# A change to a kernel

A Trainium2 kernel in Tile. Each change is traced through the code before it is run; then its result is given, and at the end why.

## The inputs

From the reference program:

~~~python
kernel_name = 'mk_gnn_preln_d1_gnn_r8_98e71b'
_drawn_inputs = setup_inputs
def setup_inputs(seed: int=0):
    np.random.seed(seed)
    _w = jnp.asarray
    def _rec_inputs():
        import jax
        import jax.numpy as jnp
        _gk = jax.random.key(seed)
        x = -0.0005121 + 1.001 * jax.random.normal(jax.random.fold_in(_gk, 1), (12500, 64), jnp.float32)
        _s = jax.random.randint(jax.random.fold_in(_gk, 2), (100000,), 0, 12500, jnp.int32)
        _d = jax.random.randint(jax.random.fold_in(_gk, 3), (100000,), 0, 12500, jnp.int32)
        _loop = jnp.arange(12500, dtype=jnp.int32)
        src = jnp.concatenate([_s, _d, _loop])
        dst = jnp.concatenate([_d, _s, _loop])
        _o = jnp.argsort(dst, stable=True)
        src = src[_o]
        dst = dst[_o]
        edge_weight1 = jax.random.uniform(jax.random.fold_in(_gk, 12), (212500, 1), jnp.float32, 0.0, 0.999999)
        return (x, src, dst, edge_weight1)
    x, src, dst, edge_weight1 = _rec_inputs()
    def _L0_gnn_setup():
        import jax, jax.numpy as jnp
        import numpy as np
        N_NODES = 6250
        N_EDGES = 100000
        NODE_NF = 64
        HIDDEN_NF = 128
        def _linear_params(key, fan_in, fan_out):
            kw, kb = jax.random.split(key)
            bound = 1.0 / np.sqrt(fan_in)
            W = jax.random.uniform(kw, (fan_in, fan_out), minval=-bound, maxval=bound, dtype=jnp.float32)
            b = jax.random.uniform(kb, (fan_out,), minval=-bound, maxval=bound, dtype=jnp.float32)
            return (W, b)
        key = jax.random.key(seed)
        ks = jax.random.split(key, 8)
        h = jax.random.normal(ks[0], (N_NODES, NODE_NF), dtype=jnp.float32)
        row = jax.random.randint(ks[1], (N_EDGES,), 0, N_NODES)
        col = jax.random.randint(ks[2], (N_EDGES,), 0, N_NODES)
        dist = jax.random.uniform(ks[3], (N_EDGES, 1), dtype=jnp.float32)
        eW1, eb1 = _linear_params(ks[4], 2 * NODE_NF + 1, HIDDEN_NF)
        eW2, eb2 = _linear_params(ks[5], HIDDEN_NF, HIDDEN_NF)
        nW1, nb1 = _linear_params(ks[6], HIDDEN_NF + NODE_NF, HIDDEN_NF)
        nW2, nb2 = _linear_params(ks[7], HIDDEN_NF, NODE_NF)
        return {'h': h, 'row': row, 'col': col, 'dist': dist, 'eW1': eW1, 'eb1': eb1, 'eW2': eW2, 'eb2': eb2, 'nW1': nW1, 'nb1': nb1, 'nW2': nW2, 'nb2': nb2}
    _L0_gnn_all = _L0_gnn_setup()
    _L0_gnn_in = {k: v for k, v in _L0_gnn_all.items() if k in ('eW1', 'eb1', 'eW2', 'eb2', 'nW1', 'nb1', 'nW2', 'nb2')}
    del _L0_gnn_all
    return {'x': x, 'src': src, 'dst': dst, 'edge_weight1': edge_weight1, 'L0_gnn_eW1': _L0_gnn_in['eW1'], 'L0_gnn_eb1': _L0_gnn_in['eb1'], 'L0_gnn_eW2': _L0_gnn_in['eW2'], 'L0_gnn_eb2': _L0_gnn_in['eb2'], 'L0_gnn_nW1': _L0_gnn_in['nW1'], 'L0_gnn_nb1': _L0_gnn_in['nb1'], 'L0_gnn_nW2': _L0_gnn_in['nW2'], 'L0_gnn_nb2': _L0_gnn_in['nb2']}
def setup_inputs(seed=0):
    import zlib
    import numpy as np
    out = dict(_drawn_inputs(seed))
    spreads = {}
    factors = {'edge_weight1': 43.543, 'L0_gnn_eb1': 2.706, 'L0_gnn_nb1': 4.602}
    for name, (base, spread) in spreads.items():
        noise = np.random.default_rng([zlib.crc32(name.encode()), seed]).standard_normal(out[name].shape)
        drawn = base * np.exp(spread * noise) if base else spread * noise
        out[name] = jnp.asarray(drawn.astype(out[name].dtype))
    for name, factor in factors.items():
        out[name] = (out[name] * factor).astype(out[name].dtype)
    return out
~~~

## The kernel

This version passes the check below. Parts that the changes do not touch are left out, as marked.

~~~python
# ... lines 1 to 3 stand in the diff
import concourse.tile as tile
from concourse import mybir
from concourse._compat import with_exitstack
from concourse.masks import make_identity
F32 = mybir.dt.float32
F16 = mybir.dt.float16
BF16 = mybir.dt.bfloat16
I32 = mybir.dt.int32
AF = mybir.ActivationFunctionType
OP = mybir.AluOpType
AX = mybir.AxisListType
PSUM = bass.MemoryType.PSUM
DRAM = bass.MemoryType.DRAM
P = 128
L = 125
WL = 30
STEP = 15
SPAN = 7 * STEP + WL
FRONT = 16
FEW = 12
NQR = 4
BLK = 1024
QR = BLK // NQR
TB = BLK // P
PAIR = 2 * BLK
BEYOND = 20
G = 4
W = 144
EPS = 1e-5
LEVELS = [(1, 18, 0), (1, 32, 0), (2, 58, 32), (2, 79, 96), (2, 101, 96), (2, 123, 96), (2, 145, 96), (2, 165, 128)]
LEVELS += [(1, 184, 0), (1, 194, 32), (1, 202, 96), (1, 208, 128)]
ENDS = [P * sum(n for n, _, _ in LEVELS[: w + 1]) for w in range(len(LEVELS))]
SURE = [end - spare for end, (_, _, spare) in zip(ENDS, LEVELS)]
# ... lines 37 to 43 stand in the diff
def rows_of(ap, parts):
    return bass.AP(tensor=ap.tensor, offset=ap.offset, ap=[[0, parts], [1, ap.shape[-1]]])
@with_exitstack
def tile_gnn(ctx: ExitStack, tc: tile.TileContext, x, src, dst, ew, eW1, eb1, eW2, eb2, nW1, nb1, nW2, nb2, out):
    nc = tc.nc
    N, D = x.shape
    H = eW2.shape[0]
    E = src.shape[0]
    assert D == 64 and H == P and N % L == 0
    NB = N // L
    assert NB % G == 0 and NB <= P
# ... lines 55 to 57 left out
    assert LEVELS[-1][1] == -(-E // BLK) and PAD < BLK and PAD % FEW == 0 and (-PAD) % QR >= FEW
    const = ctx.enter_context(tc.tile_pool(name="const", bufs=1))
    dram = ctx.enter_context(tc.tile_pool(name="dram", bufs=1, space=DRAM))
    q = dram.tile([(NB * CAP + 1) * P, W], F32, name="q")
    zeros = const.tile([ZP, P * G * W // ZP], F32, name="zeros")
    nc.gpsimd.memset(zeros, 0.0)
    quads = q[: NB * ROWS, :].rearrange("(b s) w -> b (s w)", s=G * ROWS)
    fills = [
        (w, B, r)
        for w, (_, _, spare) in enumerate(LEVELS)
        for r in range(SURE[w], ENDS[w], P)
        for B in range(0, NB // G, ZB)
    ]
    ready_at = {w: FILL0 + FILL_EACH * i + FILL_LATE for i, (w, _, _) in enumerate(fills)}
    filled = {w: [] for w in ready_at}
    def fill(w, B, r):
        part = quads[B : B + ZB, r * G * W : min(r + P, ENDS[w]) * G * W].rearrange("b (r n) -> r b n", r=ZP)
        i = nc.scalar.dma_start(part, zeros[:, None, : part.shape[-1]].to_broadcast(list(part.shape))).ins
        for group in ("rows", "loads"):
            tc.declare_no_dep(i, group=group, reason="rows of ranks that lie before the empty slots")
        tc.add_to_no_dep_group(f"fills{w}", i)
        filled[w].append(i.name)
    def rows16(dma, to, of):
        for part in (slice(0, 112), slice(112, L)):
            dma(to[part], of[part])
    CH = 12
    NE, EARLY = 16, 30
    x_rows = x.rearrange("(l b) d -> l b d", b=NB)
    ident = const.tile([P, P], F32, name="ident")
    make_identity(nc, ident)
    identb = const.tile([P, P], BF16, name="identb")
    nc.vector.tensor_copy(identb, ident)
# ... lines 90 to 95 left out
    nodes_i = const.tile([P, L], I32, name="nodes_i")
    nc.gpsimd.iota(nodes_i, pattern=[[1, L]], base=1, channel_multiplier=0)
# ... lines 98 to 101 left out
    nodes1 = const.tile([P, L], F32, name="nodes1")
    nc.vector.tensor_copy(nodes1, nodes_i)
    w1 = const.tile([P, 2, H], F32, name="w1")
    w1n = const.tile([P, H], F32, name="w1n")
    for a in range(2):
        half = slice(a * D, (a + 1) * D)
        nc.gpsimd.dma_start(w1[half, :, :], eW1[: 2 * D, :].rearrange("(s k) f -> k s f", s=2))
        nc.gpsimd.dma_start(w1n[half, :], nW1[:D, :])
# ... lines 110 to 113 left out
    w2 = const.tile([P, H], F32, name="w2")
    nc.gpsimd.dma_start(w2, eW2)
    w1g = const.tile([P, H], F32, name="w1g")
    nc.gpsimd.dma_start(w1g, nW1[D:, :])
# ... lines 118 to 120 left out
    nc.gpsimd.dma_start(nb1c, bass.AP(tensor=nb1.tensor, offset=nb1.offset, ap=[[1, P], [1, 1]]))
    b2r = const.tile([1, G, H], F32, name="b2r")
    nc.gpsimd.dma_start(b2r, bass.AP(tensor=eb2.tensor, offset=eb2.offset, ap=[[0, 1], [0, G], [1, H]]))
    eb2r = b2r[:, 0, :]
    nb2b = const.tile([P, D], F32, name="nb2b")
    nc.gpsimd.dma_start(nb2b, rows_of(nb2, P))
    same = const.tile([P, 1], F32, name="same")
# ... lines 128 to 131 left out
    nc.vector.scalar_tensor_tensor(same, plus, -32.0, part, op0=OP.mult, op1=OP.add)
    nc.vector.tensor_scalar(plus, same, float(WL + 1), None, op0=OP.is_equal)
    nc.vector.scalar_tensor_tensor(same, plus, -1e6, same, op0=OP.mult, op1=OP.add)
    ones = const.tile([1, P], F32, name="ones")
    nc.vector.memset(ones, 1.0)
    before = const.tile([P, P], BF16, name="before")
    nc.vector.tensor_scalar(before, ahead_i, 0.0, float(G), op0=OP.is_gt, op1=OP.mult)
    rest = const.tile([P, P], BF16, name="rest")
    nc.vector.tensor_scalar(rest, ahead_i, 0.5, float(G), op0=OP.is_lt, op1=OP.mult)
    early = const.tile([P, TB, TB], F32, name="early")
    nc.vector.tensor_scalar(early, early_i, 0.0, float(G), op0=OP.is_gt, op1=OP.mult)
    flag_i = const.tile([1, 1], I32, name="flag_i")
    bad = const.tile([P, 2], F32, name="bad")
    nc.vector.memset(bad, 0.0)
    ta = dram.tile([P * NB, H], F32, name="ta")
    tb = dram.tile([P * NB, H], F32, name="tb")
# ... lines 148 to 163 stand in the diff
    numbers = const.tile([P, NB, TB], BF16, name="numbers")
    nc.vector.tensor_copy(numbers, nodes1[:, :NB, None].to_broadcast([P, NB, TB]))
    locE = const.tile([P, 2 * TB, NP], F32, name="locE")
    offE = const.tile([P, 2 * TB, NP], F32, name="offE")
    base_i = const.tile([1, NP], I32, name="base_i")
    NW = 3
    wins = [const.tile([P, 2, 2, H], F32, name=f"win{i}") for i in range(NW)]
    for win in wins:
        nc.vector.memset(win, 0.0)
    def extra_rows(dma):
        dma(tb0[:FRONT], zeros[:FRONT, :H])
        for win in wins:
            for i, row in enumerate((eW1[2 * D : 2 * D + 1, :], eb1)):
                of = bass.AP(tensor=row.tensor, offset=row.offset, ap=[[0, 2], [0, 2], [1, H]])
                for a in range(2):
                    dma(win[a * 32 + WL + i :: 64, :, a, :], of)
    out_rows = out.rearrange("(l b) d -> l b d", b=NB)
    def nodes_in(B, sb):
        b = B * G
        xr = sb.tile([L, G, D], F32, name="xr")
        rows16(nc.sync.dma_start, xr, x_rows[:, b : b + G, :])
        nc.gpsimd.tensor_tensor(xr, xr, nb2b[:L, None, :].to_broadcast([L, G, D]), op=OP.add)
        zh = sb.tile([P, 2, G // 2, L], F32, name="zh")
        nc.sync.dma_start(zh, zd[:, B])
        return xr, zh
    def node_part(B, ps, sb, tag):
        b = B * G
        hr = sb.tile([P, G // 2, P], F32, name="hrn", tag="hr")
        nc.sync.dma_start(hr, hd[:, b // 2 : b // 2 + G // 2, :])
        for _ in range(6):
            yield
        z = [ps.tile([P, G // 2, L], F32, name="zp", tag=tag) for _ in range(2)]
        for a in range(2):
            half = slice(a * D, (a + 1) * D)
            nc.tensor.matmul(z[a], w1n[half, :], hr[half, :, :L], start=True, stop=True)
        zh = sb.tile([P, G, H], F32, name="zn", tag="got")
        zh = zh.rearrange("p b h -> p (b h)")[:, : G * L].rearrange("p (a i l) -> p a i l", a=2, l=L)
        for a in range(2):
            nc.scalar.copy(zh[:, a], z[a])
        yield
        nc.sync.dma_start(zd[:, B], zh)
        yield
    unsent = []
# ... lines 207 to 222 stand in the diff
        for t in range(G):
            nc.tensor.matmul(o[:, t, :], zs[:, t % 2, t // 2, :], w2n, start=True, stop=True)
        yield
        os_ = sb.tile([L, G, D], F32, name="os")
        nc.vector.tensor_tensor(os_, o, xr, op=OP.add)
        unsent.append((out_rows[:, b : b + G, :], os_))
    NQ = 4
# ... lines 230 to 247 stand in the diff
        sums = []
        blk, lists = {}, {}
        nblocks = -(-E // BLK)
        needed = [min(w for w, (_, end, _) in enumerate(LEVELS) if s < end) for s in range(nblocks)]
        def load_rows(s):
            if s < nblocks:
                p, g = s // 2, s % 2
                if g == 0:
                    bc = ld.tile([P, 2, QR], BF16, name="bc")
                    lists[p] = [bc, None]
                bc, _ = lists[p]
                if g == 0 or p == 0:
                    m = 1 if p == 0 else 2
                    r = dests[p, 0, g]
                    of = bass.AP(tensor=r.tensor, offset=r.offset, ap=[[2 * QR, NQR], [0, 32], [1, m * QR]])
                    nc.sync.dma_start(bc[:, g : g + m].rearrange("p g e -> p (g e)"), of)
                blk[s] = [bc[:, g]]
        def windows(p):
            table, front, end = (tb, FRONT, NB * P) if 2 * p >= EARLY else (tb0, 0, NE * P)
            if p == 0:
                table, end = tb0[: FRONT + G * P], G * P
            assert 2 * p < EARLY or len(done_b) == NB // G
            at = nc.sync.value_load(base_i[:, p : p + 1], min_val=front, max_val=FRONT + end - SPAN)
            for a in range(NQR):
                rows = table[bass.ds(at - front, SPAN), :]
                of = [[H, WL], [NQR * STEP * H, 2], [1, H]]
                of = bass.AP(tensor=rows.tensor, offset=rows.offset + a * STEP * H, ap=of)
                nc.sync.dma_start(wins[p % NW][a * 32 : a * 32 + WL, :, a % 2, :], of)
# ... lines 276 to 285 left out
        def weights(s):
            if s < nblocks:
# ... lines 288 to 291 left out
                if m == 2 or e0 + BLK <= E:
                    of = bass.AP(tensor=ew.tensor, offset=ew.offset + e0, ap=[[QR, NQR], [BLK, m], [1, QR]])
                    nc.sync.dma_start(lists[p][1][WL::32, g : g + m, :], of)
                else:
                    for a in range(NQR):
                        m = min(QR, E - e0 - a * QR)
                        if m > 0:
                            of = bass.AP(tensor=ew.tensor, offset=ew.offset + e0 + a * QR, ap=[[m, 1], [1, m]])
                            nc.sync.dma_start(pick[a * 32 + WL : a * 32 + WL + 1, :m], of)
        def count(s):
# ... lines 302 to 341 left out
            if g == 0:
                assert p in scaled
                both = bkB[:, p, :].rearrange("p (g t) -> p g t", g=2)
                wide = [P, 2, TB, TB]
# ... lines 346 to 357 left out
            to = top.tile([P, TB], I32, name="to")
# ... lines 359 to 363 left out
        def send(s):
            p, g = s // 2, s % 2
            assert p in scaled
            _, win, pick, to = blk.pop(s)
# ... lines 368 to 372 left out
            for t in range(2):
                for i, n_of in enumerate(halves):
                    if n_of[t]:
                        at = slice(64 * i, 64 * i + 64)
                        nc.tensor.matmul(
                            qps[i][:, t, : n_of[t]], pick[at, t * P : (t + 1) * P], win[at, : n_of[t]], start=True, stop=True
                        )
            parts = []
            for i, qp in enumerate(qps):
                qs = qsp.tile([P, 2, 2, W], F32, name="qs")
                same = [(slice(0, 2), 2)] if halves[i] == [2, 2] else [
                    (slice(t, t + 1), k) for t, k in enumerate(halves[i]) if k
                ]
                for ts, k in same:
                    nc.scalar.copy(qs[:, ts, :k, :H], qp[:, ts, :k, :])
                parts.append((i, same, qs))
            for i, same, qs in parts:
                places = locE[:, g * TB : (g + 1) * TB, p].rearrange("p (i a t) -> p i t a", a=2, i=2)
                for ts, k in same:
                    at = places[:, i, ts, :k]
                    nc.scalar.copy(qs[:, ts, :k, H:], at[:, :, :, None].to_broadcast(list(at.shape) + [W - H]))
                for a in range(2):
                    for t in range(2):
# ... lines 396 to 399 left out
                        ins = nc.gpsimd.indirect_dma_start(
                            out=q[:],
                            out_offset=bass.IndirectOffsetOnAxis(ap=to[:k, j : j + 1], axis=0),
                            in_=qs[:k, t, a, :],
                            in_offset=None,
                        ).ins
                        tc.declare_no_dep(ins, group="rows", reason="each edge has a row of its own")
                        tc.declare_no_dep(ins, group="loads", reason="loaded ranks were full before")
                        for w in filled:
                            if s < ready_at[w]:
                                tc.declare_no_dep(ins, group=f"fills{w}", reason="ranks before the empty slots")
                            for zeroed in filled[w] if s >= ready_at[w] else []:
                                tc.add_manual_dep(ins, zeroed, AFTER)
                        tc.add_to_no_dep_group("rows", ins)
                        tc.add_to_no_dep_group(f"rows{needed[s]}", ins)
                        last_rows[s] = ins
                yield
        last_rows = {}
        def send_all(s0, s1):
            for s in range(s0, s1):
                load(s + 2)
                i, rest = divmod(s - FILL0, FILL_EACH)
                if rest == 0 and 0 <= i < len(fills):
                    fill(*fills[i])
                for j, _ in enumerate(itertools.zip_longest(send(s), count(s + 1))):
# ... lines 425 to 457 stand in the diff
                if lap and not ndp and B <= LAST_KEPT:
                    a = kept[B] = lap[0].tile([P, G, H], F32, name=f"al{B}")
# ... lines 460 to 553 stand in the diff
            xs = xs[:, :n, :]
            wide = [P, n, D]
            mean = fp.tile([P, NE], F32, name="mean")[:, :n]
            nc.vector.tensor_reduce(mean, xs, AX.X, OP.add)
            nc.vector.tensor_scalar(mean, mean, 1.0 / D, None, op0=OP.mult)
            cen = fp1.tile([P, NE, D], F32, name="cen")[:, :n]
            nc.vector.tensor_tensor(cen, xs, mean[:, :, None].to_broadcast(wide), op=OP.subtract)
            if early:
# ... lines 562 to 571 left out
            nc.vector.scalar_tensor_tensor(xs, cen, 0.0, var[:, :, None].to_broadcast(wide), op0=OP.max, op1=OP.mult)
            yield
        def turned(xs, g):
            ht = mm.tile([P, G // 2, P], F32, name="ht", tag="mm")
            for i in range(G // 2):
                nc.tensor.transpose(
                    ht[:, i, :], xs[:, g + 2 * i : g + 2 * i + 2, :].rearrange("p j d -> p (j d)"), ident
                )
            hr = fp.tile([P, G // 2, P], F32, name="hr")
            nc.scalar.copy(hr, ht)
            return hr
        def first_rows(g):
# ... lines 584 to 590 stand in the diff
        def loaded(b0, n, xs):
            for part_ in (slice(0, 112), slice(112, L)):
                nc.sync.dma_start(xs[part_, :n, :], x_rows[part_, b0 : b0 + n, :])
            yield
        def normed(b0, n, xs):
            yield from norm(xs, n)
            yield
            ready.add(b0)
        def products(b0, g, xs):
            assert b0 in ready
            b = b0 + g
            hr = turned(xs, g)
            yield
            if b // G in FIRST_KEPT:
# ... lines 605 to 617 stand in the diff
            yield
        def turns(todo, width):
            todo, doing = [x if type(x) is tuple else (None, x) for x in todo], []
            while todo or doing:
                if todo and len(doing) < width and (todo[0][0] is None or todo[0][0] in ready):
                    doing.append(todo.pop(0)[1])
                for d in list(doing):
                    if next(d, 0) == 0:
                        doing.remove(d)
                    else:
                        yield
        def destinations():
# ... lines 630 to 632 left out
            nc.vector.tensor_scalar(lim, part[:NP], EARLY / 2 - 0.5, float((NB - NE) * P), op0=OP.is_gt, op1=OP.mult)
# ... lines 634 to 640 left out
            nc.scalar.copy(f, dstR)
            assert -(-LAST // QR) == 2 * NQR - 1
# ... lines 643 to 648 left out
            for g in range(2):
                nc.vector.tensor_tensor(
                    rowsD[:, :, g, :],
                    fv[:, NQR * g : NQR * (g + 1), :],
                    lo[:, NQR * g : NQR * (g + 1), None].to_broadcast([NP, NQR, QR]),
# ... lines 654 to 658 left out
            lot = mm.tile([1, NP], F32, name="lot", tag="mm")
            nc.tensor.transpose(lot, base, ident[:NP, :NP])
            nc.scalar.copy(base_i, lot)
            yield
        def by_edges():
            for k0 in range(0, 2 * TB, 4):
                tr = mm.tile([P, 4, NP], F32, name="tr", tag="mm")
                for k in range(4):
                    nc.tensor.transpose(tr[:, k, :], sf[:, (k0 + k) * P : (k0 + k + 1) * P], ident[:NP, :NP])
                nc.scalar.add(srcE[:, k0 : k0 + 4, :], tr, float(NB + 1))
                yield
        def sources(p0, p1):
            v, loc = srcE[:, :, p0:p1], locE[:, :, p0:p1]
            nc.vector.tensor_scalar(loc, v, 0.5 - NB / 2 - (NB + 1), 1.0 / NB, op0=OP.add, op1=OP.mult)
            nc.vector.tensor_scalar(loc, loc, float(3 * 2**22), None, op0=OP.add)
            nc.vector.tensor_scalar(loc, loc, -float(3 * 2**22), None, op0=OP.add)
            yield
            nc.vector.tensor_scalar(loc, loc, 1.0, None, op0=OP.add)
            nc.vector.scalar_tensor_tensor(bkE[:, :, p0:p1], loc, -float(NB), v, op0=OP.mult, op1=OP.add)
# ... lines 678 to 690 left out
        def scale(p0, p1):
# ... lines 692 to 697 left out
            nc.vector.scalar_tensor_tensor(offE[:, :, p0:p1], q4, float(ROWS * G - G), v, op0=OP.mult, op1=OP.add)
            scaled.update(range(p0, p1))
        def checks():
            ends = lp.tile([NP, 2, 2 * NQR], F32, name="ends")
            for i, (op, sign, limit) in enumerate(((OP.max, 1.0, WL - 0.5), (OP.min, -1.0, 0.5))):
# ... lines 703 to 708 left out
        def groups():
            starts = list(range(0, NB, CH))
            size = lambda b0: min(CH, NB - b0)
            of = [(b0, size(b0), xss[i % len(xss)]) for i, b0 in enumerate(starts)]
            todo = [loaded(*of[0]), loaded(*of[1]), normed(*of[0])]
            for i, b0 in enumerate(starts):
                if i + 2 < len(starts):
                    todo.append((b0, loaded(*of[i + 2])))
                todo += [(b0, products(b0, g, of[i][2])) for g in range(0, size(b0), G)]
                if i + 1 < len(starts):
                    todo.insert(len(todo) - size(b0) // G + 1, normed(*of[i + 1]))
# ... lines 720 to 725 stand in the diff
        fp1 = feeding.enter_context(tc.tile_pool(name="fp1", bufs=1, side="right"))
        xss = [fp1.tile([P, CH, D], F32, name=f"xs{i}") for i in range(3)]
        for xs in xss:
            nc.gpsimd.memset(xs, 0.0)
        with tc.tile_pool(name="lists", bufs=1, side="right") as lp:
            x0 = lp.tile([P, NE, D], F32, name="x0")
            x0_rows = x[: NE * P, :].rearrange("(j p) d -> p j d", p=P)
            nc.sync.dma_start(x0[:, :G, :], x0_rows[:, :G, :])
# ... lines 734 to 744 left out
            vec = lambda v, lo_, n, m: bass.AP(tensor=v.tensor, offset=v.offset + lo_, ap=[[m, n], [1, m]])
            for to, v, queue in ((dstR, dst, nc.scalar), (srcR, src, nc.sync)):
                for p0, p1 in ((0, 96), (96, NP - 1)):
                    queue.dma_start(to[p0:p1, :], vec(v, p0 * PAIR, p1 - p0, PAIR))
                queue.dma_start(to[NP - 1 : NP, :LAST], vec(v, (NP - 1) * PAIR, 1, LAST))
            last = bass.AP(tensor=dst.tensor, offset=dst.offset + E - FEW, ap=[[PAD, 1], [0, PAD // FEW], [1, FEW]])
            nc.scalar.dma_start(dstR[NP - 1 : NP, LAST:].rearrange("p (r e) -> p r e", e=FEW), last)
            root = lp.tile([1, 1], F32, name="root")
            nc.scalar.activation(root, ones[:, :1], AF.Sqrt)
# ... lines 754 to 757 left out
            next(near)
            next(places)
            list(near)
            next(table)
            next(places)
            nc.scalar.copy(sf[:, :BLK], srcR[:, :BLK])
            list(table)
            nc.scalar.copy(sf[:, BLK:], srcR[:, BLK:])
            list(places)
            load_rows(0)
            load_rows(1)
            next(far)
            list(by_edges())
            list(sources(0, FIRST))
            list(scale(0, FIRST))
            load(0)
            counting = count(0)
            next(counting)
            todo = groups()
            list(counting)
            load(1)
            for _ in range(2):
                list(todo.pop(0))
            sending = send_all(0, 2 * FIRST)
            feed = itertools.chain(far, *(first_rows(g) for g in range(G, NE, G)))
            for _ in range(2 * PIECES):
                next(sending)
                for _ in range(2):
                    next(feed, None)
            list(feed)
            windows(1)
            later = turns([node_part(B, mm, fp, "mm") for B in range(NB // G)], 3)
            feed = itertools.chain(sources(FIRST, NP), scale(FIRST, NP), checks(), turns(todo, 3), later)
            for _ in sending:
                for _ in range(4):
                    next(feed, None)
# ... lines 794 to 803 stand in the diff
        LEAD = 3 * PIECES
        total = PIECES * (nblocks - 2 * FIRST)
        goal_of = lambda w: min(PIECES * (LEVELS[w][1] - 2 * FIRST) + LEAD, total)
        for done in range(1, goal_of(0) + 1):
            next(pieces)
            for _ in range(3):
                next(feed, None)
        for i in range(NQ):
            fetch(i)
# ... lines 813 to 820 stand in the diff
            for s in turn:
                if s is None:
                    while len(marks) > 1 and at >= marks[1][0]:
                        marks.pop(0)
                    if len(marks) > 1:
                        (t0, n0), (t1, n1) = marks[:2]
                        goal = n0 + (n1 - n0) * (at + 1 - t0) / (t1 - t0)
                        while done + 1 <= goal + 0.001:
                            next(pieces, None)
                            done += 1
                    at += 1
                    for _ in range(2):
# ... lines 833 to 848 stand in the diff
                nc.vector.tensor_tensor(s, bad[:, 0:1], bad[:, 1:2], op=OP.add)
                nc.tensor.transpose(fp, s, ident)
# ... lines 851 to 859 stand in the diff
        general_sums(tc, N, E, NB, H, src, dst, ew, ta, tb, aggT, w1d, eb1b, w2, ident, ones, eb2r, part)
        with tc.tile_pool(name="fin", bufs=2) as fin, tc.tile_pool(name="fps", bufs=4, space=PSUM) as fps:
            for B in range(NB // G):
                for _ in nodes(B, *nodes_in(B, fin), fps, fin, "fps"):
                    pass
            send_out()
def general_sums(tc, N, E, NB, H, src, dst, ew, ta, tb, aggT, w1d, eb1b, w2, ident, ones, eb2r, part):
    nc = tc.nc
    NR = -(-(N + P) // P)
    ET = E // P
    with ExitStack() as ctx:
        gd = ctx.enter_context(tc.tile_pool(name="gd", bufs=1, space=DRAM))
        gc = ctx.enter_context(tc.tile_pool(name="gc", bufs=1))
        gw = ctx.enter_context(tc.tile_pool(name="gw", bufs=1))
        gp = ctx.enter_context(tc.tile_pool(name="gp", bufs=1, space=PSUM))
# ... lines 875 to 877 left out
        nc.sync.dma_start(
            sums.rearrange("(p r) d -> p r d", r=NR), zero[:, None, :].to_broadcast([P, NR, H])
# ... lines 880 to 882 left out
        before = gc.tile([P, P], F32, name="before")
        nc.vector.tensor_scalar(before, diff, 0.0, None, op0=OP.is_lt)
        spare = gc.tile([P, 1], F32, name="spare")
        nc.vector.tensor_scalar(spare, part, float(N), None, op0=OP.add)
        def tile_of(at, n):
            col = lambda v: v[bass.ds(at, n)].rearrange("(p o) -> p o", o=1)
# ... lines 889 to 893 left out
            nc.sync.dma_start(w[:n], ew[bass.ds(at, n), :])
# ... lines 895 to 897 left out
            for k, (idx, table) in enumerate(((si, ta[:]), (di, tb[:]))):
                got = gw.tile([P, H], F32, name=f"got{k}")
                nc.gpsimd.indirect_dma_start(
                    out=got[:n],
                    out_offset=None,
                    in_=table,
                    in_offset=bass.IndirectOffsetOnAxis(ap=idx[:n, :], axis=0),
                )
                nc.vector.tensor_tensor(pre[:n], pre[:n], got[:n], op=OP.add)
# ... lines 907 to 909 left out
            nc.tensor.transpose(srow[:n, :n], sf[:n].to_broadcast([n, n]), ident[:n, :n])
            same = gw.tile([P, P], F32, name="same")
# ... lines 912 to 916 left out
            to = gw.tile([P, 1], F32, name="gto")
# ... lines 918 to 921 left out
            pt = gp.tile([P, P], F32, name="gpt")
            nc.tensor.transpose(pt[:, :n], pre[:n], ident[:n, :n])
            e1 = gw.tile([P, P], F32, name="ge1")
            nc.scalar.activation(e1[:, :n], pt[:, :n], AF.Silu)
            p2 = gp.tile([P, H], F32, name="gp2")
            nc.tensor.matmul(p2[:n], ones[:, :n], eb2r, start=True, stop=False)
            nc.tensor.matmul(p2[:n], e1[:, :n], w2, start=False, stop=True)
            e2 = gw.tile([P, H], F32, name="ge2")
            nc.scalar.activation(e2[:n], p2[:n], AF.Silu)
            ps = gp.tile([P, H], F32, name="gps")
# ... lines 932 to 945 left out
        for b in range(NB):
            sb = gw.tile([L, H], F32, name="sb")
# ... lines 948 to 956 left out
def kernel(**inputs):
# ... lines 958 to 964 left out
    for name in _INS:
        a = _np.ascontiguousarray(inputs[name])
        arrays[f"in_{name}_dram"] = a
        args.append(nc.dram_tensor(f"in_{name}_dram", a.shape, _mybir.dt.from_np(a.dtype), kind="ExternalInput").ap())
    for i, (shape, dtype) in enumerate(_OUTS):
        dt = _mybir.dt.from_np(_np.dtype(dtype))
        args.append(nc.dram_tensor(f"out_{i}_dram", shape, dt, kind="ExternalOutput").ap())
# ... lines 972 to 975 left out
~~~

## The check

Each version is built for the chip and then run in the instruction-level simulator with its race detector on. The run must end, and the outputs must be finite and agree with the reference within bounds. A version can fail by a data race, a semaphore race, a deadlock, NaN or inf, wrong values, a read of memory that it has not written, or a refusal by the build. The simulator fills memory that was never written with NaN and refuses most reads of bytes that still belong to an earlier tile. Tile gives a tile its slot at its first write; tiles of one tag take their slots in the order in which the code first writes them, while other ready work may be reordered; a deadlock over slots is found when the kernel is built.

## Change 1, to the kernel above

~~~diff
--- before.py
+++ after.py
@@ -1,3 +1,4 @@
+import functools
 import itertools
 from contextlib import ExitStack
 import concourse.bass as bass
@@ -37,7 +38,7 @@
 ROWS = ENDS[-1]
 CAP = ROWS // P
 FIRST = 4
-FIRST_KEPT, LAST_KEPT = (0, 2, 5, 7, 10, 12, 15, 17, 20), 21
+FIRST_KEPT, LAST_KEPT = (), 13
 ZP, ZB = 96, 5
 FILL0, FILL_EACH, FILL_LATE = 22, 2, 8
 AFTER = mybir.DependencyInfo(mybir.DependencyClass.Sync, mybir.DependencyReason.DATA)
@@ -148,16 +149,14 @@
     dests = dram.tile([NP, NQR, 2, QR], BF16, name="dests")
     tb0 = dram.tile([FRONT + P * NE, H], F32, name="tb0")
     ta_buckets, tb_buckets = (t.rearrange("(l b) f -> l b f", b=NB) for t in (ta, tb))
-    def product(s, hr, ps, tag, to):
-        abs_ = []
+    def product(s, hr, ps, to):
+        ab = ps.tile([P, 2, 4 * H], F32, name="ab", tag="pt")
         for a in range(2):
             half = slice(a * D, (a + 1) * D)
-            ab = ps.tile([P, G // 2, H], F32, name="ab", tag=tag)
             for i in range(G // 2):
-                nc.tensor.matmul(ab[:, i], hr[half, i, :], w1[half, s, :], start=True, stop=True)
-            abs_.append(ab)
-        for a in range(2):
-            nc.scalar.copy(to.rearrange("l (i a) h -> l a i h", a=2)[:, a], abs_[a])
+                nc.tensor.matmul(ab[:, a, i * H : i * H + H], hr[half, i, :], w1[half, s, :], start=True, stop=True)
+        to = to.rearrange("l (i a) h -> l a i h", a=2)
+        nc.scalar.copy(to, ab[:, :, : G // 2 * H].rearrange("l a (i h) -> l a i h", h=H))
     hd = dram.tile([P, NB // 2, P], F32, name="hd")
     zd = dram.tile([P, NB // G, 2, G // 2, L], F32, name="zd")
     bkB = const.tile([P, NP, 2 * TB], BF16, name="bkB")
@@ -207,16 +206,15 @@
     def send_out():
         while unsent:
             rows16(nc.sync.dma_start, *unsent.pop(0))
-    def nodes(B, xr, zh, ps, sb, tag):
+    def nodes(B, xr, zh, ps, sb, tag, zb=None):
         b = B * G
         zs = sb.tile([P, 2, G // 2, L], F32, name="zs", bufs=3)
-        z = [ps.tile([P, G // 2, L], F32, name="z", tag=tag) for _ in range(2)]
+        z = zb if zb is not None else ps.tile([P, 2, G // 2, L], F32, name="z", tag=tag)
         for a in range(2):
-            nc.tensor.matmul(z[a], w1g, aggT[:, b + a : b + G : 2, :], start=True, stop=True)
+            nc.tensor.matmul(z[:, a], w1g, aggT[:, b + a : b + G : 2, :], start=True, stop=True)
         send_out()
         yield
-        for a in range(2):
-            nc.vector.tensor_tensor(zs[:, a], z[a], zh[:, a], op=OP.add)
+        nc.vector.tensor_tensor(zs, z, zh, op=OP.add)
         nc.scalar.activation(zs, zs, AF.Silu, bias=nb1c)
         yield
         o = ps.tile([L, G, D], F32, name="o", tag=tag)
@@ -230,18 +228,19 @@
     ld = ctx.enter_context(tc.tile_pool(name="ld", bufs=2))
     wk = ctx.enter_context(tc.tile_pool(name="wk", bufs=2))
     cnt = ctx.enter_context(tc.tile_pool(name="cnt", bufs=1))
-    qsp = ctx.enter_context(tc.tile_pool(name="qs", bufs=8))
     top = ctx.enter_context(tc.tile_pool(name="to", bufs=4))
     with ExitStack() as work:
-        mm = work.enter_context(tc.tile_pool(name="mm", bufs=4, space=PSUM))
-        p2p = work.enter_context(tc.tile_pool(name="p2", bufs=2, space=PSUM))
+        mm = work.enter_context(tc.tile_pool(name="mm", bufs=2, space=PSUM))
+        ptp = work.enter_context(tc.tile_pool(name="pt", bufs=1, space=PSUM))
+        p2p = work.enter_context(tc.tile_pool(name="p2", bufs=1, space=PSUM))
         sgp = work.enter_context(tc.tile_pool(name="sg", bufs=1, space=PSUM))
         work.enter_context(
             tc.manual_schedule(
                 engines={mybir.EngineType.PE, mybir.EngineType.DVE, mybir.EngineType.Activation, mybir.EngineType.SP}
             )
         )
-        full = sgp.tile([P, NB], F32, name="counts")
+        cb = sgp.tile([P, 4 * P], F32, name="counts")
+        full, zb = cb[:, :NB], cb[:, : G * L].rearrange("p (a i l) -> p a i l", a=2, l=L)
         nc.tensor.matmul(full, before, identb[:, :NB], start=True, stop=True)
         nc.vector.memset(full, -1.0)
         mine = cnt.tile([P, NB, TB], F32, name="mine")
@@ -425,33 +424,43 @@
                     pending[needed[s]] -= j == PIECES - 1
                     yield
         batches = [(w, B, n) for w, (n, _, _) in enumerate(LEVELS) for B in range(NB // G)]
-        steps = [(w, B, n, g) for w, B, n in batches for g in range(n)]
+        flat = [(w, B, n) for w, B, n in batches for _ in range(n)]
+        steps = [list(dict.fromkeys(flat[i : i + 2])) for i in range(0, len(flat), 2)]
+        assert all(sum(n for _, _, n in s) == 2 for s in steps)
+        U = 2 * G
         PIECES = 1 + TB // G
         pending = [needed.count(w) for w in range(len(LEVELS))]
         batch, st = {}, {}
-        most = max(n for _, _, n in batches)
-        def fetch(i):
-            if i >= len(batches):
+        def fetch(k):
+            if k >= len(steps):
                 return
-            c, B, n = batches[i]
+            qt = ld2.tile([P, U, W], F32, name="qt")
+            for c, same in itertools.groupby(steps[k], lambda x: x[0]):
+                same = list(same)
+                _, B, n = same[0]
+                i, m = steps[k].index(same[0]), len(same)
+                at = q[B * G * ROWS + G * (ENDS[c] - n * P), :]
+                of = bass.AP(
+                    tensor=at.tensor, offset=at.offset, ap=[[G * n * W, P], [G * ROWS * W, m], [1, G * n * W]]
+                )
+                to = qt[:, i * G : (i + m * n) * G, :].rearrange("p (m j) w -> p m (j w)", m=m)
+                ins = nc.sync.dma_start(to, of).ins
+                for later in range(c + 1, len(LEVELS)):
+                    tc.declare_no_dep(ins, group=f"rows{later}", reason="these ranks were full before")
+                tc.add_manual_dep(ins, last_rows[LEVELS[c][1] - 1].name, AFTER)
+                tc.add_to_no_dep_group("loads", ins)
             assert not any(pending[: c + 1])
+            st[k] = {"qt": qt}
+        def s_a(k):
+            st[k]["a"] = [rows_of_a(c, B) for c, B, _ in steps[k]]
+        def rows_of_a(c, B):
             while B not in done_a:
                 next(feed)
-            at = B * G * ROWS + G * (ENDS[c] - n * P)
-            qt = ld2.tile([P, G * most, W], F32, name="qt")
-            ins = nc.sync.dma_start(
-                qt[:, : G * n, :].rearrange("p j w -> p (j w)"),
-                q[at : at + G * n * P, :].rearrange("(p j) w -> p (j w)", p=P),
-            ).ins
-            for later in range(c + 1, len(LEVELS)):
-                tc.declare_no_dep(ins, group=f"rows{later}", reason="these ranks were full before")
-            tc.add_manual_dep(ins, last_rows[LEVELS[c][1] - 1].name, AFTER)
-            tc.add_to_no_dep_group("loads", ins)
             if c == len(LEVELS) - 1 and not ndp:
                 kept.clear()
                 keeping.close()
                 holding.close()
-                for name, bufs in (("nd_in", NQ + 5), ("nd", 2), ("al", NQ)):
+                for name, bufs in (("nd_in", 8), ("nd", 2), ("al", 6)):
                     ndp.append(work.enter_context(tc.tile_pool(name=name, bufs=bufs, side="right")))
             a = kept.get(B)
             if a is None:
@@ -460,94 +469,114 @@
                 elif ndp:
                     a = ndp[2].tile([P, G, H], F32, name="a_last")
                 else:
-                    a = ld2.tile([P, G, H], F32, name="a", bufs=NQ - 1)
+                    a = ld2.tile([P, G, H], F32, name="a", bufs=NQ)
                 nc.sync.dma_start(a, ta_buckets[:, B * G : B * G + G])
-            batch[c, B] = [qt, a, None]
-            if c == len(LEVELS) - 1:
-                node_in[B] = nodes_in(B, ndp[0])
+            return a
         def of(k):
-            c, B, n, g = steps[k]
-            return batch[c, B], [((g * G + t) % n * G + (g * G + t) // n, (g * G + t) // n) for t in range(G)]
+            n = steps[k][0][2]
+            return st[k]["qt"], st[k]["a"], [(u % n * G + u // n, u // n) for u in range(U)]
         def s_lr(k):
-            (qt, _, _), tiles = of(k)
+            qt, _, tiles = of(k)
             loc = qt.rearrange("p j w -> p (j w)").bitcast(BF16)
-            lr = mm.tile([P, G, P], F32, name="lr", tag="mm")
-            for t, (j, _) in enumerate(tiles):
+            lr = mm.tile([P, U, P], BF16, name="lr", tag="mm")
+            for u, (j, _) in enumerate(tiles):
                 at = 2 * (j * W + H) + 1
-                nc.tensor.matmul(lr[:L, t, :], loc[:, at : at + 1].to_broadcast([P, L]), identb, start=True, stop=True)
-            st[k] = {"lr": lr}
+                nc.tensor.transpose(lr[:L, u, :], loc[:, at : at + 1].to_broadcast([P, L]), identb)
+            st[k]["lr"] = lr
         def s_one_t(k):
-            oneT = wk.tile([L, G, P], F32, name="oneT")
+            oneT = sw.tile([L, U, P], F32, name="oneT")
             nc.vector.tensor_scalar(oneT, st[k].pop("lr")[:L], part1[:L, :], None, op0=OP.is_equal)
             st[k]["oneT"] = oneT
         def s_pt(k):
-            (qt, a, _), tiles = of(k)
+            qt, a, tiles = of(k)
             oneT = st[k].pop("oneT")
-            pt = mm.tile([P, G, P], F32, name="pt", tag="mm")
-            for t, (j, _) in enumerate(tiles):
+            pt = ptp.tile([P, U, P], F32, name="pt")
+            for u, (j, _) in enumerate(tiles):
                 nc.tensor.matmul(
-                    pt[:, t, :], qt[:, j, :H], ident, is_transpose=True, start=t == 0, stop=False, skip_group_check=True
+                    pt[:, u, :], qt[:, j, :H], ident, is_transpose=True, start=u % G == 0, stop=False,
+                    skip_group_check=True,
                 )
-            for b, same in itertools.groupby(range(G), lambda t: tiles[t][1]):
+            for b, same in itertools.groupby(range(U), lambda u: tiles[u][1]):
                 same = list(same)
                 cols = slice(same[0], same[-1] + 1)
                 nc.tensor.matmul(
-                    pt[:, cols, :], a[:L, b, :], oneT[:, cols, :], start=False, stop=True, skip_group_check=True
+                    pt[:, cols, :], a[b // G][:L, b % G, :], oneT[:, cols, :], start=False, stop=True,
+                    skip_group_check=True,
                 )
-            e1 = wk.tile([P, G, P], F32, name="e1")
+            e1 = sw.tile([P, U, P], F32, name="e1")
             nc.scalar.activation(e1, pt, AF.Silu)
             st[k]["e1"] = e1
         def s_one(k):
-            (qt, _, _), tiles = of(k)
-            c, B, n, g = steps[k]
-            wide = [P, G // n, n, L]
-            loc = qt[:, : G * n, H : H + 1].rearrange("p (j b) w -> p b j w", b=G)
-            one = wk.tile([P, G, L], F32, name="one")
+            qt, _, _ = of(k)
+            n = steps[k][0][2]
+            wide = [P, U // n, n, L]
+            loc = qt[:, :, H : H + 1].rearrange("p (j b) w -> p b j w", j=n)
+            one = sw.tile([P, U, L], F32, name="one")
             nc.vector.tensor_tensor(
                 one.rearrange("p (b j) l -> p b j l", j=n),
                 nodes1[:, None, None, :].to_broadcast(wide),
-                loc[:, tiles[0][1] : tiles[0][1] + G // n].to_broadcast(wide),
+                loc.to_broadcast(wide),
                 op=OP.is_equal,
             )
             st[k]["one"] = one
-            if g == n - 1:
-                fetch(c * (NB // G) + B + NQ)
+            fetch(k + NQ)
+            for c, B, _ in steps[k]:
+                if c == len(LEVELS) - 1:
+                    node_in[B] = nodes_in(B, ndp[0])
         def s_bias(k):
-            p2 = p2p.tile([P, G, H], F32, name="p2")
-            nc.scalar.copy(p2, b2f)
+            p2 = p2p.tile([P, U, H], F32, name="p2")
+            nc.scalar.copy(
+                p2.rearrange("p (i g) h -> p i (g h)", i=2),
+                b2f.rearrange("p g h -> p (g h)")[:, None, :].to_broadcast([P, 2, G * H]),
+            )
             st[k]["p2"] = p2
         def s_p2(k):
             e1, p2 = st[k].pop("e1"), st[k].pop("p2")
-            for t in range(G):
+            for u in range(U):
                 nc.tensor.matmul(
-                    p2[:, t, :], e1[:, t, :], w2, start=False, stop=t == G - 1, skip_group_check=True
+                    p2[:, u, :], e1[:, u, :], w2, start=False, stop=u % G == G - 1, skip_group_check=True
                 )
-            e2 = wk.tile([P, G, H], F32, name="e2")
+            e2 = sw.tile([P, U, H], F32, name="e2")
             nc.scalar.activation(e2, p2, AF.Silu)
             st[k]["e2"] = e2
-        def s_seg(k):
-            c, B, n, g = steps[k]
-            item, tiles = of(k)
-            if g == 0:
-                item[2] = sgp.tile([P, G, L], F32, name="seg")
-            e2, one = st[k].pop("e2"), st[k].pop("one")
-            for t, (j, b) in enumerate(tiles):
-                nc.tensor.matmul(item[2][:, b, :], e2[:, t, :], one[:, t, :], start=j < G, stop=j >= G * (n - 1))
-        def s_add(k):
-            c, B, n, g = steps[k]
-            if g < n - 1:
+        def s_seg(half, k):
+            e2, one, n = st[k]["e2"], st[k]["one"], steps[k][0][2]
+            if half == 0 or n == 1:
+                st[k]["seg"] = sgp.tile([P, G, L], F32, name="seg")
+            for u in range(half * G, half * G + G):
+                b, j = u // n % G, u % n
+                nc.tensor.matmul(
+                    st[k]["seg"][:, b, :], e2[:, u, :], one[:, u, :], start=j == 0, stop=j == n - 1
+                )
+        def s_add(half, k):
+            n = steps[k][0][2]
+            if half < n - 1:
                 return
+            c, B, _ = steps[k][half if n == 1 else 0]
             v = aggT[:, B * G : B * G + G, :]
-            seg = batch.pop((c, B))[2]
+            seg = st[k].pop("seg")
             if c == 0:
                 nc.vector.tensor_copy(v, seg)
             else:
                 nc.vector.tensor_tensor(v, v, seg, op=OP.add)
             if c == len(LEVELS) - 1:
-                tails.append(nodes(B, *node_in.pop(B), mm, ndp[1], "mm"))
-        tails, node_in = [], {}
+                tails.append(B)
+            if half == 1:
+                st.pop(k)
+        def tick():
+            for t in list(going):
+                t[1] += 1
+                if next(t[0], 0) == 0:
+                    going.remove(t)
+            if tails and all(i > 2 for _, i in going):
+                B = tails.pop(0)
+                going.append([nodes(B, *node_in.pop(B), mm, ndp[1], "mm", zb), 1])
+                next(going[-1][0])
+        tails, going, node_in = [], [], {}
+        add, seg = (lambda half: functools.partial(s_add, half)), (lambda half: functools.partial(s_seg, half))
         turn = [
-            (s_pt, 1), (s_add, -2), (s_one_t, 2), None, (s_bias, 1), (s_p2, 0), (s_one, 0), None, (s_seg, -1), None, (s_lr, 3), None,
+            (s_pt, 1), (s_a, 3), (s_one_t, 2), (add(1), -2), (s_one, 0), None, None, (s_p2, 0), (s_bias, 1), None,
+            (seg(0), -1), None, (add(0), -1), None, (seg(1), -1), None, (s_lr, 3),
         ]
         hooks = sum(1 for s in turn if s is None)
         def norm(xs, n, early=False):
@@ -584,7 +613,7 @@
             hr = turned(x0, g)
             yield
             got = fp.tile([P, G, H], F32, name="got")
-            product(1, hr, mm, "mm", got)
+            product(1, hr, ptp, got)
             yield
             nc.scalar.dma_start(tb0[FRONT:].rearrange("(j p) f -> p j f", p=P)[:, g : g + G, :], got)
             yield
@@ -605,13 +634,13 @@
                 rows_a = kept[b // G] = eap.tile([P, G, H], F32, name=f"ae{b // G}")
             else:
                 rows_a = fp.tile([P, G, H], F32, name="rows_a")
-            product(0, hr, mm, "mm", rows_a)
+            product(0, hr, ptp, rows_a)
             nc.sync.dma_start(hd[:, b // 2 : (b + G) // 2, :], hr)
             yield
             nc.sync.dma_start(ta_buckets[:, b : b + G, :], rows_a)
             done_a.append(b // G)
             got = fp.tile([P, G, H], F32, name="got")
-            product(1, hr, mm, "mm", got)
+            product(1, hr, ptp, got)
             yield
             nc.sync.dma_start(tb_buckets[:, b : b + G, :], got)
             done_b.append(b // G)
@@ -720,6 +749,7 @@
             return todo
         done_a, done_b, ready, scaled = [], [], set(), set()
         holding, keeping, kept = ExitStack(), ExitStack(), {}
+        qsp = holding.enter_context(tc.tile_pool(name="qs", bufs=8, side="right"))
         eap = holding.enter_context(tc.tile_pool(name="ea", bufs=1, side="right"))
         feeding = ExitStack()
         fp = feeding.enter_context(tc.tile_pool(name="fp", bufs=3, side="right"))
@@ -794,10 +824,11 @@
         aggp = ctx.enter_context(tc.tile_pool(name="aggp", bufs=1))
         aggT = aggp.tile([P, NB, L], F32, name="aggT")
         b2f = aggp.tile([P, G, H], F32, name="b2f")
-        for _ in range(2):
-            p2 = p2p.tile([P, G, H], F32, name="p2")
-            nc.tensor.matmul(p2, ones, b2r, start=True, stop=True)
-            nc.scalar.copy(b2f, p2)
+        p2 = p2p.tile([P, 2, G, H], F32, name="p2")
+        for i in range(2):
+            nc.tensor.matmul(p2[:, i], ones, b2r, start=True, stop=True)
+        nc.scalar.copy(b2f, p2[:, 0])
+        sw = work.enter_context(tc.tile_pool(name="sw", bufs=2))
         ld2 = work.enter_context(tc.tile_pool(name="ld2", bufs=NQ))
         ndp, lap = [], []
         pieces = send_all(2 * FIRST, nblocks)
@@ -813,8 +844,7 @@
         first = -3
         marks = [(0, goal_of(0))]
         for w in range(1, len(LEVELS)):
-            start = w * (NB // G) - NQ
-            by = sum(x[2] for x in batches[: start + 1]) - 2
+            by = sum(n for _, _, n in batches[: w * (NB // G)]) // 2 - NQ - 0.5
             marks.append((hooks * (by - first), goal_of(w)))
         at = 0
         for k in range(first, len(steps) + 2):
@@ -833,16 +863,12 @@
                         if not lap and next(feed, 0) == 0:
                             feeding.close()
                             lap.append(keeping.enter_context(tc.tile_pool(name="la", bufs=1, side="right")))
-                    if tails:
-                        both = tails[at % 2 :: 2][:1] if len(tails) > 1 else tails[:1] * (at % 2)
-                        for t in both:
-                            if next(t, 0) == 0:
-                                tails.remove(t)
+                    tick()
                 else:
                     f, ahead = s
                     if 0 <= k + ahead < len(steps):
                         f(k + ahead)
-            if k == len(steps) - 8:
+            if k == len(steps) - 4:
                 assert done == total
                 fp = mm.tile([1, P], F32, name="fp", tag="mm")
                 s = cnt.tile([P, 1], F32, name="s")
@@ -851,9 +877,8 @@
                 m = cnt.tile([1, 1], F32, name="m")
                 nc.vector.tensor_reduce(m, fp, AX.X, OP.max)
                 nc.vector.tensor_copy(flag_i, m)
-        for t in tails:
-            for _ in t:
-                pass
+        while tails or going:
+            tick()
         send_out()
     flag = nc.values_load(flag_i[0:1, 0:1], min_val=0, max_val=1000)
     with tc.If(flag > 0):
~~~

### Trace

1. Hunks, in order.
 - `functools` import; `FIRST_KEPT` emptied, `LAST_KEPT` 21 to 13.
 - `product`: one two-bank `ab` under tag "pt", one copy.
 - `nodes`: one z tile, optionally `zb`.
 - PSUM pools: `mm` 4 to 2, new `pt` 1, `p2` 2 to 1; `counts` widened to a bank and shared with `zb`.
 - Steps become eight tiles wide; `fetch`, `s_*`, `tick` and `turn` are rewritten; `sw` holds oneT, e1, one and e2.
 - `qsp` moves to `holding`, on the right side.
 - b2f/p2 start-up, marks, the flag's place (`len(steps) - 4`) and the final drain change.

2. PSUM banks. `lr` is 8·128·2 = 2048 B, one bank, so `mm` takes 2. `pt`/`ab` are 4096 B: 2 banks. `p2` 2, `counts` 1, `seg` (2000 B) 1. The sum is 8, exactly full. The tiles of lines 302-341 and 368-372 are not printed, so their tags cannot be checked.

3. `product`. Half a writes `ab[:, a, ...]`, and each a spans 4·H fp32 = 2 KiB, so the two row tiles (partitions 0-63 and 64-127) never share a bank. That is what the Trainium skill's PSUM page demands of row tiles. The copy reads `[P][2][2][128]`, and `to` is rearranged to the same order. Closed.

4. Steps by hand. NB = 100, so there are 25 batches a level. `flat` has 50 entries for levels 0 and 1, 300 for 2 to 7, 100 for 8 to 11: 450, 225 steps. Step 12 is (0,24),(1,0); n=2 entries start at 50, even, and collapse to one batch. Step 212 is (10,24),(11,0); step 224 is (11,23),(11,24). The sum assertion holds.

5. `fetch`. For n=1, m=2 the source is `[[G*n*W,P],[G*ROWS*W,m],[1,G*n*W]]`, and the target `qt[:, 0:8]` viewed as `p m (j w)`: shapes agree. Step 12 makes two groups with m=1, i=0 then 1. n=2 gives the old contiguous rows. Each group has its manual dependency on its own level's last rows. Is that row written by then? Level 1 first appears in `fetch(12)`, called at turn 8; the mark is at 6·(7.5+3) = 63 hooks, before turn 8 begins at 66. Level 0 is served by the first loop. Closed.

6. Index maps. n=2: u gives j = u%2·4 + u//2, b = u//2; `one` is laid out `(b j)`, so u = b·2+j agrees. n=1: j = b = u, and `a[b // G]` picks the second batch for u≥4. `s_pt` column groups are at most 2 wide and stay within a bank.

7. `pt` flags: `start=u % G == 0` clears once per bank, later transposes find clear bits and overwrite, and the fp32 transpose sets bits by the PSUM page, so `a·oneT` adds. `seg`: for n=2 each b runs j=0 then j=1 before the next b starts, so a later clear meets only finished sums. For n=1 the half-0 tile is read by `add(0)` before `seg(1)` writes; `add(1),-2` precedes the next `seg(0)`. One slot suffices.

8. `p2` has no start flag in `s_p2`. Are both banks' bits set? `nc.tensor.matmul(p2[:, i], ones, b2r, start=True` for i = 0, 1 covers 512 columns in each bank, and with bufs=1 there is only that slot. ScalarE bias writes leave bits alone. Order: `s_p2(k)` ends in Silu on ACT, then `s_bias(k+1)` on ACT. Closed.

9. `lr` as bf16 transposes. Input and output are both bf16, 128 columns from 256 B offsets, so element pairs are aligned words. Locations are small integers, exact in the upper half-word. VectorE may read bf16 from PSUM. Legal.

10. Slots in SBUF. `qt`: the last reader is `s_one(k)`, then `fetch(k + NQ)` reuses it. `a`: at turn t, after `s_pt(t+1)`, steps t+2 and t+3 are live, two tiles each: 4, matching `bufs=NQ`. `a_last` needs 4 of 6. e2 and one: written in turn k, last read by `seg(1)` in turn k+1; two slots suffice.

11. Closing `keeping` and `holding` happens in `s_a(212)`, at (11,0). Could step 211 or 212 still hold a kept tile of the closed pool? Step 211 is B 22, 23 and step 212's first is B 24, all above 13, so they live in `ld2`. The smaller `LAST_KEPT` removes the hazard. `qs` is finished, since `fetch(212)` asserted every pending count zero. Right-side order qs, ea, fp, la unwinds properly.

12. `zb` shares the `counts` bank. Nodes start only at level 11, after all sends; Tile tracks the same tile `cb`. Two start flags in that bank belong to single-matmul groups. In `tick`, z of B+1 is written when B is at i=3 at the earliest, after B's add read it at i=2.

13. `mm` with two slots. `lr` is held from the turn's end to `s_one_t`, with no hook between. `s_a` may run `next(feed)` there, but only until products appear, each needing one `ht` copied at once. `node_part` takes two tiles, at hooks or in the loop before the first turn, where no `lr` lives.

14. The sharp case: `fp` at k = 221 comes after `lr(224)`. `tensor_reduce(m, fp, ...)` stands on DVE before `s_one_t`, so if `o` also held a slot, PE and DVE would wait on each other. Hooks: B0 arrives at turn 214 before H1; o at H3, read at H4. B1 arrives before H5: i=1 at H5, i=2 at H6, o at the next H1, freed at H2; B2 starts at H1, o at H3, freed H4. The pattern repeats, so at each turn's end the running node is at i=2 and holds no `o`. One slot is free for `fp`. Closed.

15. `nd_in` with 8 slots: at `s_one(k)` steps k, k-1, k-2 need 6, and step k-3's second node ended by H4 of turn k-1. `os` is sent by the next node's `send_out` within two slots.

16. SBUF: e1, e2, one and oneT double (about 16 KiB more), a and la grow by about 4, ea (18) and eight early la tiles change places; the total is nearly level but cannot be formed from printed lines.

17. Weighing: no fault found. The riskiest access is the `fp` transpose with two `mm` slots, closed by the hook order in `turn` and the condition `all(i > 2 ...)`. What remains is the unseen `mm` use in `count` and `send`, a possible deadlock, and SBUF space. The forecast is a pass.

Verdict before the run: it passes the check (chance of passing: 75 in 100).

### Result

The version passed the check.

## Why change 1 passed

A near version deadlocked:

~~~text
DeadlockException: Deadlock detected!
Tile a_2416 (needed by I-2417, InstDMACopy from kernel.py::472) is waiting for a slot of tag 'a' (without tag= or offset=, a tile's tag is its name) of pool 'ld2' (bufs=4); all of that tag's slots are held by a_2404, a_2406, a_2410, a_2412.
If the tiles on a line above must be live at the same time, raise bufs= for their tag or give some of them another tag.
  line 996, in kernel: with _tile.TileContext(nc) as tc:
~~~

From that version to this one:

~~~diff
--- before.py
+++ after.py
@@ -436,5 +436,4 @@
                 return
             qt = ld2.tile([P, U, W], F32, name="qt")
-            rows = [fetch_a(*x) for x in steps[k]]
             for c, same in itertools.groupby(steps[k], lambda x: x[0]):
                 same = list(same)
@@ -451,7 +450,9 @@
                 tc.add_manual_dep(ins, last_rows[LEVELS[c][1] - 1].name, AFTER)
                 tc.add_to_no_dep_group("loads", ins)
-            st[k] = {"qt": qt, "a": rows}
-        def fetch_a(c, B, n):
             assert not any(pending[: c + 1])
+            st[k] = {"qt": qt}
+        def s_a(k):
+            st[k]["a"] = [rows_of_a(c, B) for c, B, _ in steps[k]]
+        def rows_of_a(c, B):
             while B not in done_a:
                 next(feed)
@@ -575,5 +576,5 @@
         add, seg = (lambda half: functools.partial(s_add, half)), (lambda half: functools.partial(s_seg, half))
         turn = [
-            (s_pt, 1), (s_one_t, 2), (add(1), -2), (s_one, 0), None, None, (s_p2, 0), (s_bias, 1), None,
+            (s_pt, 1), (s_a, 3), (s_one_t, 2), (add(1), -2), (s_one, 0), None, None, (s_p2, 0), (s_bias, 1), None,
             (seg(0), -1), None, (add(0), -1), None, (seg(1), -1), None, (s_lr, 3),
         ]
~~~

The place most likely to break is tag 'a' of pool 'ld2', which has NQ = 4 slots. A step with n=1 spans two batches and so needs two `a` tiles.

The near version loaded them inside `fetch`, by `rows = [fetch_a(*x) for x in steps[k]]`. The opening `for i in range(NQ): fetch(i)` then asks for eight tiles before any `s_pt` has released one. The message shows four holders and a_2416 waiting. Likely these are the two tiles each of steps 0 and 1, with step 2's first tile waiting. SP is under `manual_schedule`, so later loads likely queue behind that DMA, among them loads that work before `s_pt(0)` needs.

This version has `fetch` load only `qt`. The line that keeps it right is `(s_pt, 1), (s_a, 3)` in `turn`. In turn k, `s_pt(k+1)` reads its rows last; then `s_a(k+3)` asks for two more. Only steps k+2 and k+3 are live, at most four tiles, and `bufs=NQ` gives four. At the start `s_a(0)`, `s_a(1)` and `s_a(2)` run in turns -3, -2 and -1, the last after `s_pt(0)`.

The rule, that a tile waits until a slot of its tag is free, comes from the message and the stated check.

On a chip. No chip run of this version is shown, and a pass in the simulator leaves that open.

The trace in hindsight. Step 10 decided it: "steps t+2 and t+3 are live, two tiles each: 4". Step 17 instead ranked the `fp` transpose riskiest; step 14's count for it holds.

Step 11 is false in "The smaller `LAST_KEPT` removes the hazard": batches 22, 23 and 24 lie above the old 21 as well as the new 13.

Step 15's "`os` is sent by the next node's `send_out`" holds only for every other node: by step 14's hooks B2 starts, and runs `send_out`, at H1, while B1's `os` is made at H2, so B3's `send_out` at H5 sends both; two slots still suffice.

Step 16 is false in "eight early la tiles change places": five leave (14, 16, 18, 19, 21) and six enter (0, 2, 5, 7, 10, 12), from 13 to 14 tiles.

Steps 2, 13 and 16 leaned on left-out lines of `count` and `send` or on a space total that could not be formed. The pass settles, for the build and simulator, that the banks, the two `mm` slots and the SBUF space suffice.

To carry over. When a pipelined step grows from one batch to two, count the tiles of each tag live between the prefetch, its opening loop included, and their last reader, against `bufs`; look-ahead sized for one load may be too deep for another.
